# A change to a kernel

A Trainium2 kernel in raw Bass. Each change is traced through the code before it is run; then its result is given, and at the end why.

## The inputs

The reference program's inputs, by name, type and shape:

~~~text
L0_attn_query: float32 [1, 1024, 256]
L0_attn_w_q: float32 [256, 2048]
L0_attn_b_q: float32 [2048]
L0_attn_w_k: float32 [256, 2048]
L0_attn_b_k: float32 [2048]
L0_attn_w_v: float32 [256, 2048]
L0_attn_b_v: float32 [2048]
L0_attn_w_o: float32 [2048, 256]
L0_attn_b_o: float32 [256]
L0_ffn_gate_w: float32 [32, 256]
L0_ffn_gate_bias: float32 [32]
L0_ffn_w1: float32 [32, 256, 128]
L0_ffn_w2: float32 [32, 128, 256]
L0_ffn_w3: float32 [32, 256, 128]
L0_ffn_shared_gate: float32 [256, 256]
L0_ffn_shared_up: float32 [256, 256]
L0_ffn_shared_down: float32 [256, 256]
L0_c: float32 [1, 256]
L0_wmod: float32 [256, 1536]
L1_attn_Wqkv_w: float32 [4096, 256]
L1_attn_Wqkv_b: float32 [4096]
L1_attn_lambda_q1: float32 [128]
L1_attn_lambda_k1: float32 [128]
L1_attn_lambda_q2: float32 [128]
L1_attn_lambda_k2: float32 [128]
L1_attn_subln_w: float32 [256]
L1_attn_out_w: float32 [256, 2048]
L1_attn_out_b: float32 [256]
L1_ffn_gate_w: float32 [704, 256]
L1_ffn_up_w: float32 [704, 256]
L1_ffn_down_w: float32 [256, 704]
L1_ffn_gate_s: float32 [704]
L1_ffn_up_s: float32 [704]
L1_ffn_down_s: float32 [256]
L1_c: float32 [1, 256]
L1_wmod: float32 [256, 1536]
L2_attn_Wq: float32 [256, 256]
L2_attn_bq: float32 [256]
L2_attn_Wk: float32 [256, 256]
L2_attn_bk: float32 [256]
L2_attn_Wv: float32 [256, 256]
L2_attn_bv: float32 [256]
L2_attn_Wo: float32 [256, 256]
L2_attn_bo: float32 [256]
L2_ffn_w_gate: float32 [1024, 256]
L2_ffn_w_up: float32 [1024, 256]
L2_ffn_w_down: float32 [256, 1024]
L2_c: float32 [1, 256]
L2_wmod: float32 [256, 1536]
L3_attn_W_in: float32 [256, 256]
L3_attn_b_in: float32 [256]
L3_attn_W_gx: float32 [8, 32, 16]
L3_attn_b_gx: float32 [8, 16]
L3_attn_W_ga: float32 [8, 32, 16]
L3_attn_b_ga: float32 [8, 16]
L3_attn_a_real: float32 [128]
L3_attn_a_imag: float32 [128]
L3_attn_W_out: float32 [256, 256]
L3_attn_b_out: float32 [256]
L3_ffn_W_base: float32 [256, 256]
L3_ffn_b_base: float32 [256]
L3_ffn_router_W: float32 [8, 256]
L3_ffn_A: float32 [8, 16, 256]
L3_ffn_Bw: float32 [8, 256, 16]
L3_c: float32 [1, 256]
L3_wmod: float32 [256, 1536]
~~~

## The kernel

This version passes the check below. Parts that the changes do not touch are left out, as marked.

~~~python
from contextlib import ExitStack
import numpy as np
import concourse.bass as bass
from concourse import mybir
F32 = mybir.dt.float32
BF16 = mybir.dt.bfloat16
U32 = mybir.dt.uint32
I32 = mybir.dt.int32
ALU = mybir.AluOpType
ACT = mybir.ActivationFunctionType
AX_X = mybir.AxisListType.X
P = 128
# ... lines 13 to 22 left out
def carve(base, *shapes):
    at, parts = 0, []
    for shape in shapes:
# ... lines 26 to 30 left out
        elif len(shape) == 3:
# ... lines 32 to 34 left out
class Core:
    def __init__(self, nc, ctx):
        self.nc = nc
        self.ctx = ctx
        self.taken = {}
        sb, ps = self.sb, self.psum
        self.ps = ps("acc", [P, 8, BANK], F32)
# ... lines 42 to 85 left out
    def sb(self, name, shape, dt, ctx=None):
        return (ctx or self.ctx).enter_context(self.nc.sbuf_tensor(self.unique(name), shape, dt))
    def psum(self, name, shape, dt):
        return self.ctx.enter_context(self.nc.psum_tensor(name, shape, dt))
    def sem(self, name, ctx=None):
        return (ctx or self.ctx).enter_context(self.nc.semaphore(self.unique(name)))
# ... lines 92 to 95 left out
        self.core, self.n, self.s = core, n, core.norm_sems
        self.layer, self.which = divmod(n, 2)
# ... lines 98 to 100 left out
        core, s = self.core, self.s
# ... lines 102 to 107 left out
        core, s = self.core, self.s
# ... lines 109 to 112 left out
        core, s = self.core, self.s
# ... lines 114 to 117 left out
        core, s = self.core, self.s
# ... lines 119 to 125 left out
        core, s = self.core, self.s
# ... lines 127 to 136 left out
        self.core, self.layer, self.s = core, layer, core.norm_sems
# ... lines 138 to 143 left out
        core, s, cols, rows = self.core, self.s, self.cols, self.rows
# ... lines 145 to 159 left out
        core, s = self.core, self.s
# ... lines 161 to 164 left out
        core, s, cols = self.core, self.s, self.cols
# ... lines 166 to 170 left out
        core, s, rows = self.core, self.s, self.rows
        before = 5 * self.layer
# ... lines 173 to 179 left out
        dve.wait_ge(s["gate"], before + 3)
        dve.tensor_scalar(gate, gate, 0.25, None, ALU.max).then_inc(s["gate"], 1)
        dve.wait_ge(s["gate"], before + 4)
        dve.scalar_tensor_tensor(out=gate, in0=core.sgn[:], scalar=-1.0, in1=gate, op0=ALU.add, op1=ALU.mult).then_inc(s["gate"], 1)
    def load_next(self, sp, A):
        if self.layer + 1 < LAYERS:
            sp.wait_ge(self.s["rows"], self.layer + 1)
            sp.dma_start(self.core.wmod[:], A[f"wmod{self.layer + 1}"]).then_inc(self.core.s_wmod, 16)
def start(core, A):
    nc = core.nc
    norm = Norm(core, 0)
    mod = Modulation(core, 0, 4, 5)
# ... lines 192 to 198 stand in the diff
            sp.dma_start(core.x[:], A["x"]).then_inc(core.s_x, 16)
            sp.dma_start(core.wmod[:], A["wmod0"]).then_inc(core.s_wmod, 16)
            core.load_early(sp, A, 0)
            mod.load_next(sp, A)
        @block.gpsimd
        def _(pool):
            pool.memset(core.half_neg[:], -0.5).then_inc(s_const, 1)
            pool.memset(core.eps[:], LN_EPS).then_inc(s_const, 1)
            pool.memset(core.ident[:], 0.0).then_inc(s_const, 1)
            pool.memset(core.ident_bf[:], 0.0).then_inc(s_const, 1)
            pool.memset(core.causal_bf[:], 0.0).then_inc(s_const, 1)
            pool.wait_ge(s_const, 5)
# ... lines 211 to 243 left out
def attention_l0(core, A, norm):
# ... lines 245 to 249 left out
    x, ht, ps = core.x, core.ht, core.ps
# ... lines 251 to 253 left out
    before = [sum(chunks[:s]) for s in range(STEPS + 1)]
# ... lines 255 to 258 left out
    GROUPS = {3: (0, 1, "q0"), 4: (1, 1, "k1"), 5: (2, 1, "q1"), 6: (3, 1, "v0"), 7: (4, 1, "v1"),
# ... lines 260 to 262 left out
    FIRST = ((0, "k0"), (0, "q0"), (0, "k1"), (0, "q1"), (0, "v0"), (0, "v1"), (1, "k0"))
    NG, NF = len(GROUPS), len(FIRST)
    with ExitStack() as ctx:
# ... lines 266 to 278 left out
        bias_loaded = core.sem("bias_loaded", ctx)
        wo_loaded = core.sem("wo_loaded", ctx)
        projected = core.sem("projected", ctx)
        kept = core.sem("kept", ctx)
        scored = core.sem("scored", ctx)
        maxed = core.sem("maxed", ctx)
        exped = core.sem("exped", ctx)
        inverted = core.sem("inverted", ctx)
        normed = core.sem("normed", ctx)
        turned = core.sem("turned", ctx)
        turned_kept = core.sem("turned_kept", ctx)
        valued = core.sem("valued", ctx)
        att_kept = core.sem("att_kept", ctx)
# ... lines 292 to 302 stand in the diff
            sp.dma_start(wo[:], A["l0_wo"]).then_inc(wo_loaded, 16)
            sp.dma_start(bo[:], A["l0_bo"].to_broadcast([P, D])).then_inc(wo_loaded, 16)
            sp.wait_ge(projected, NF - 1)
            sp.dma_start(w[0][:], A["l0_wqkv"][2]).then_inc(w_sem[0], 16)
            with sp.Fori(0, PAIRS - 2) as p:
                sp.wait_ge(projected, p * NG + NF + index_of[1, "v1"] + 1)
                sp.dma_start(w[1][:], A["l0_wqkv"][bass.ds(2 * p + 3, 1)].rearrange("a p n -> (a p) n")).then_inc(w_sem[1], 16)
                sp.wait_ge(projected, p * NG + NF + index_of[0, "v1"] + 1)
                sp.dma_start(w[0][:], A["l0_wqkv"][bass.ds(2 * p + 4, 1)].rearrange("a p n -> (a p) n")).then_inc(w_sem[0], 16)
            sp.wait_ge(projected, (PAIRS - 2) * NG + NF + index_of[1, "v1"] + 1)
            sp.dma_start(w[1][:], A["l0_wqkv"][HEADS - 1]).then_inc(w_sem[1], 16)
            sp.wait_ge(att_kept, 4 * PAIRS + 1)
            core.load_arena(sp, A, 0)
# ... lines 316 to 323 stand in the diff
                        last = pe.matmul(W, w[b][:, (part * KT + k) * HD:(part * KT + k + 1) * HD], ht[:, k, c * BANK:c * BANK + BANK],
                                         start=(k == 0), stop=(k == KT - 1))
                else:
                    for j in range(4):
                        t = (4 * c + j) * P
                        for k in range(KT):
                            last = pe.matmul(W[:, j * P:j * P + P], ht[:, k, t:t + P], w[b][:, (part * KT + k) * HD:(part * KT + k + 1) * HD],
                                             start=(k == 0), stop=(k == KT - 1))
                last.then_inc(projected, 1)
            def scores(p, s):
                b, i = (s // TILES) % 2, s % TILES
                pe.wait_ge(exped, STEPS * p + s - 2 + 1 + CREDIT)
                n = causal_blocks(i) * P
# ... lines 337 to 351 left out
            def values(p, s):
# ... lines 353 to 355 left out
                for j in range(causal_blocks(i)):
                    if j % 4 == 0:
                        pe.wait_ge(turned_kept, PER_PAIR * p + before[s] + j // 4 + 1 + CREDIT)
                    last = pe.matmul(V[:, (i % 4) * P:(i % 4) * P + P], v[b][:, j, :], probs_t[:, s % 2, j, :],
                                     start=(j == 0), stop=(j == causal_blocks(i) - 1))
                last.then_inc(valued, 1)
            def pair(p, is_last):
                for s in range(1, STEPS + (not is_last)):
                    if s == TILES:
                        pe.wait_ge(kept, NG * p + NF + index_of[1, "q1"] + 1)
                    if s == STEPS:
                        pe.wait_ge(kept, NG * p + NF + index_of[0, "q1"] + 1)
                    scores(p, s)
                    transposes(p, s - 1)
                    if s in GROUPS and not (is_last and s >= TILES):
# ... lines 371 to 375 left out
                        group(b, what, NG * p + NF + j)
                    if s - 1 == 0:
                        pe.wait_ge(kept, NG * p + NF - 1)
                    if s - 1 == TILES:
                        pe.wait_ge(kept, NG * p + NF + index_of[1, "v1"] + 1)
# ... lines 381 to 384 left out
            for n, (b, what) in enumerate(FIRST):
                group(b, what, n)
                if n == 5:
                    pe.wait_ge(kept, 4)
# ... lines 389 to 395 left out
            pe.wait_ge(att_kept, 4 * PAIRS + 1)
            for i in range(TILES):
                if i >= 2:
                    pe.wait_ge(added, i - 1)
                for h in range(HEADS):
                    last = pe.matmul(S[i % 2][:, 0:D], att[:, h, i * P:i * P + P], wo[:, h, :],
                                     start=(h == 0), stop=(h == HEADS - 1))
                last.then_inc(outed, 1)
                if i >= 1:
                    norm.turn(pe, i - 1, T)
            norm.turn(pe, TILES - 1, T)
        @block.scalar
        def _(act):
# ... lines 409 to 414 stand in the diff
                                   ACT.Copy).then_inc(kept, 1)
                else:
                    act.activation(kt[b][:, c * BANK:c * BANK + BANK], W, ACT.Identity,
                                   bias=w[b][:, BIAS_K:BIAS_K + 1]).then_inc(kept, 1)
            def exps(p, s):
                n = causal_blocks(s % TILES) * P
                act.wait_ge(maxed, STEPS * p + s + 1)
                act.wait_ge(turned, turned_by(p, s - 2))
                act.activation(probs[:, s % 2, 0:n], S[s % 2][:, 0:n], ACT.Exp, bias=nmax[:, s % 2:s % 2 + 1],
                               accum_out=rsum[:, s % 2:s % 2 + 1]).then_inc(exped, 1)
            def pair(p, is_last):
                for s in range(1, STEPS + (not is_last)):
                    if s < STEPS:
# ... lines 428 to 430 left out
                    if s in GROUPS and not (is_last and s >= TILES):
                        j, b, what = GROUPS[s]
                        if what[0] != "q":
                            keep(b, what, NG * p + NF + j)
# ... lines 435 to 439 left out
            with act.Fori(0, PAIRS - 1) as p:
                pair(p, False)
            pair(PAIRS - 1, True)
            for i in range(TILES):
                norm.keep(act, i, T)
        @block.gpsimd
        def _(pool):
            for i in range(TILES):
                norm.root(pool, i)
        @block.vector
        def _(dve):
            dve.sem_inc(turned_kept, CREDIT)
# ... lines 452 to 457 stand in the diff
            def keep_att(p, s):
                dve.wait_ge(valued, STEPS * p + s + 1 + CREDIT)
                h, c = 2 * p + s // TILES, (s % TILES) // 4
                dve.tensor_scalar(att[:, bass.ds(h, 1), c * BANK:c * BANK + BANK].rearrange("p a t -> p (a t)"), V,
                                  bias_v[:, bass.ds(h, 1)], None, ALU.add).then_inc(att_kept, 1)
            def maxes(p, s):
                n = causal_blocks(s % TILES) * P
                dve.wait_ge(scored, STEPS * p + s + 1)
                dve.tensor_reduce(nmax[:, s % 2:s % 2 + 1], S[s % 2][:, 0:n], AX_X, ALU.max,
                                  negate=True).then_inc(maxed, 1)
            def scale_rows(p, s):
                n = causal_blocks(s % TILES) * P
# ... lines 470 to 484 left out
            def pair(p, is_last):
                for s in range(1, STEPS + (not is_last)):
# ... lines 487 to 490 left out
                    if s in GROUPS and GROUPS[s][2][0] == "q" and not (is_last and s >= TILES):
                        keep_q(GROUPS[s][1], GROUPS[s][2], NG * p + NF + GROUPS[s][0])
# ... lines 493 to 523 left out
EXPERTS, TOP, GROUPS_OF, TOP_GROUPS, GROUP = 32, 4, 4, 2, 8
# ... lines 525 to 531 left out
def moe(core, A, norm):
    nc = core.nc
    x, xn, ht, ps = core.x, core.xn, core.ht, core.ps
    with ExitStack() as moe_ctx:
# ... lines 536 to 540 left out
        picked = core.sb("picked", [P, TILES * TOP, D], F32, moe_ctx)
        wexp = [core.sb(f"wexp{r}", [P, 2 * 2 * KT * FFN + 2 * D], F32, moe_ctx) for r in range(RING)]
        loaded = [core.sem(f"e_loaded{r}", moe_ctx) for r in range(RING)]
        route(core, A, slots_in, idx, wk, shared, picked, wexp, loaded)
        experts(core, A, slots_in, slots_out, wexp, loaded)
        combine(core, slots_out, idx, wk, shared, picked, norm)
def route(core, A, slots_in, idx, wk, shared, picked, wexp, loaded):
    nc = core.nc
    x, xn, ht, ps = core.x, core.xn, core.ht, core.ps
    with ExitStack() as ctx:
# ... lines 551 to 581 left out
        zeroed = core.sem("zeroed", ctx)
        gated = core.sem("r_gated", ctx)
        sigmoid_done = core.sem("sigmoid_done", ctx)
        step = core.sem("route_step", ctx)
        chosen_done = core.sem("chosen_done", ctx)
        placed = core.sem("placed", ctx)
        idx_done = core.sem("idx_done", ctx)
        scattered = core.sem("scattered", ctx)
        upped = core.sem("upped", ctx)
        silued = core.sem("silued", ctx)
        hid_done = core.sem("hid_done", ctx)
        downed = core.sem("downed", ctx)
        shared_done = core.sem("shared_done", ctx)
# ... lines 595 to 601 stand in the diff
            for r in range(RING):
                sp.dma_start(wexp[r][:], A["l0_wexp"][r]).then_inc(loaded[r], 16)
            sp.wait_ge(const_done, 6)
            for q in range(4):
                sp.dma_start(slots_in.rearrange("(q p r) d -> q p (r d)", q=4, p=P)[q], zero[:]).then_inc(zeroed, 16)
            mod.load_next(sp, A)
            sp.wait_ge(zeroed, 64)
        @block.gpsimd
        def _(pool):
            pool.memset(zero[:], 0.0).then_inc(const_done, 1)
            pool.memset(earlier[:], 1.0).then_inc(const_done, 1)
            pool.memset(ones_bf[:], 1.0).then_inc(const_done, 1)
            pool.iota(iota_e[:], pattern=[[1, EXPERTS]], base=0, channel_multiplier=0,
                      allow_small_or_imprecise_dtypes=True).then_inc(const_done, 1)
            pool.memset(gsum[:], PAD).then_inc(const_done, 1)
            pool.wait_ge(const_done, 5)
            pool.affine_select(out=earlier[:], in_=earlier[:], compare_op=ALU.is_gt, fill=0.0, base=0,
                               pattern=[[1, P]], channel_multiplier=-1).then_inc(const_done, 1)
            pool.memset(picked[:], 0.0)
            pool.wait_ge(zeroed, 64)
            pool.wait_ge(idx_done, 1)
            for i in range(TILES):
                for k in range(TOP):
                    j = i * TOP + k
                    pool.indirect_dma_start(out=slots_in, out_offset=bass.IndirectOffsetOnAxis(ap=idx[:, j:j + 1], axis=0),
                                            in_=xn[:, i, :], in_offset=None, bounds_check=SLOTS - 1,
                                            oob_is_err=False).then_inc(scattered, 16)
            pool.wait_ge(scattered, 16 * TILES * TOP)
        @block.tensor
        def _(pe):
            pe.wait_ge(core.arena_in, 16)
            for i in range(TILES):
                for k in range(KT):
                    last = pe.matmul(logits[:, i * EXPERTS:(i + 1) * EXPERTS], ht[:, k, i * P:i * P + P], gw[:, k, :],
                                     start=(k == 0), stop=(k == KT - 1))
# ... lines 637 to 680 left out
        def _(dve):
# ... lines 682 to 740 left out
                hidden(n)
            dve.wait_ge(placed, 1)
            for i in range(TILES):
                last = dve.tensor_tensor(prod[:, i, :, :], hot[:, i, :, :], where[:, i:i + 1, :].to_broadcast([P, TOP, EXPERTS]), ALU.mult)
            after(last)
            after(dve.tensor_reduce(pos4[:].rearrange("p t k -> p (t k)"), prod3, AX_X, ALU.add))
            after(dve.scalar_tensor_tensor(out=slot[:], in0=eidf[:], scalar=float(CAP), in1=pos4[:], op0=ALU.mult, op1=ALU.add))
            after(dve.tensor_scalar(late[:], pos4[:], float(CAP), DROPPED, ALU.is_ge, ALU.mult))
            dve.tensor_tensor(idx[:], slot[:].rearrange("p t k -> p (t k)"), late[:].rearrange("p t k -> p (t k)"), ALU.add).then_inc(idx_done, 1)
            after(dve.tensor_scalar(early[:], pos4[:], float(CAP), None, ALU.is_lt))
            dve.tensor_tensor(wk[:], s4[:].rearrange("p t k -> p (t k)"), early[:].rearrange("p t k -> p (t k)"), ALU.mult)
            mod.keep_cols(dve)
            mod.keep_rows(dve)
            for n in range(2, KT * CHUNKS):
                hidden(n)
def experts(core, A, slots_in, slots_out, wexp, loaded):
    nc = core.nc
    ps = core.ps
    PAIRS = EXPERTS // 2
    ROUNDS = PAIRS // RING
    with ExitStack() as ctx:
        rows = [core.sb(f"rows{r}", [P, D], F32, ctx) for r in range(RING)]
        w13, w2 = zip(*(carve(wexp[r], (4, KT, FFN), (2, D)) for r in range(RING)))
        bt = [core.sb(f"bt{r}", [P, KT, P], F32, ctx) for r in range(2)]
        sil = [core.sb(f"sil{r}", [P, P], F32, ctx) for r in range(2)]
        hid = [core.sb(f"ehid{r}", [P, P], F32, ctx) for r in range(2)]
        res = [core.sb(f"res{r}", [P, D], F32, ctx) for r in range(RING)]
        rows_loaded = [core.sem(f"rows_loaded{r}", ctx) for r in range(RING)]
        turned = core.sem("e_turned", ctx)
        bt_kept = core.sem("bt_kept", ctx)
        upped = core.sem("e_upped", ctx)
        silued = core.sem("e_silued", ctx)
        hid_done = core.sem("e_hid", ctx)
        downed = core.sem("e_downed", ctx)
        res_kept = core.sem("res_kept", ctx)
        stored = [core.sem(f"e_stored{r}", ctx) for r in range(RING)]
        in_rows = slots_in.rearrange("(q p) d -> q p d", p=P)
        out_rows = slots_out.rearrange("(q p) d -> q p d", p=P)
        T = [ps[:, b, 0:D].rearrange("p (k t) -> p k t", k=KT) for b in range(2)]
# ... lines 780 to 786 stand in the diff
                for r in range(RING):
                    q = bass.ds(g * RING + RING + r, 1)
                    sp.wait_ge(downed, RING * g + r + 1 + CREDIT)
                    sp.dma_start(wexp[r][:], A["l0_wexp"][q].rearrange("a p n -> (a p) n")).then_inc(loaded[r], 16)
        @block.tensor
        def _(pe):
            pe.sem_inc(downed, CREDIT)
            pe.sem_inc(upped, CREDIT)
            def turn(g, r):
                q = RING * g + r
                pe.wait_ge(rows_loaded[r], 16 * (g + 1))
                pe.wait_ge(bt_kept, q - 2 + 1 + CREDIT)
                for k in range(KT):
# ... lines 800 to 820 left out
            def round_(g, is_last):
                for r in range(RING):
                    if r + 1 < RING:
                        turn(g, r + 1)
                    elif not is_last:
# ... lines 826 to 835 left out
        def _(act):
# ... lines 837 to 850 left out
            def round_(g, is_last):
                for r in range(RING):
                    if r + 1 < RING:
                        keep_turned(g, r + 1)
                    elif not is_last:
# ... lines 856 to 890 left out
        @block.gpsimd
        def _(pool):
            with pool.Fori(0, ROUNDS) as g:
                for r in range(RING):
                    q = g * RING + r
                    pool.wait_ge(res_kept, q + 1 + CREDIT)
                    pool.dma_start(out_rows[bass.ds(q, 1)].rearrange("a p n -> (a p) n"), res[r][:]).then_inc(stored[r], 16)
            for r in range(RING):
                pool.wait_ge(stored[r], 16 * ROUNDS)
def combine(core, slots_out, idx, wk, shared, picked, norm):
    nc = core.nc
    with ExitStack() as ctx:
        gathered = [core.sem(f"gathered{i}", ctx) for i in range(TILES // 2)]
# ... lines 904 to 910 stand in the diff
                if i >= LAG:
                    norm.root(pool, i - LAG)
                for k in range(TOP):
                    j = i * TOP + k
                    pool.indirect_dma_start(out=picked[:, j, :], out_offset=None, in_=slots_out,
                                            in_offset=bass.IndirectOffsetOnAxis(ap=idx[:, j:j + 1], axis=0),
                                            bounds_check=SLOTS - 1, oob_is_err=False).then_inc(gathered[i // 2], 16)
            for i in range(TILES - LAG, TILES):
                norm.root(pool, i)
        @block.tensor
        def _(pe):
            for i in range(TILES):
                norm.turn(pe, i, banks)
# ... lines 924 to 928 left out
        def _(dve):
            n = 0
            for i in range(TILES):
                if i % 2 == 0:
                    dve.wait_ge(gathered[i // 2], 2 * 16 * TOP)
                for k in range(TOP):
                    j = i * TOP + k
                    dve.scalar_tensor_tensor(out=shared[:, i, :], in0=picked[:, j, :], scalar=wk[:, j:j + 1],
# ... lines 937 to 950 left out
def attention_l1(core, A, norm):
    nc = core.nc
    GROUPS, HD, MAPS = 4, 128, 2
# ... lines 954 to 958 left out
    x, ht, ps = core.x, core.ht, core.ps
# ... lines 960 to 964 left out
    FIRST = [(None, "k", 0, 0), (0, "q", 0, 0), (None, "k", 0, 1), (0, "q", 0, 1), (0, "q", 1, 0), (0, "q", 1, 1),
             (None, "v", 0, 0)]
    NF = len(FIRST)
# ... lines 968 to 983 left out
    with ExitStack() as ctx:
# ... lines 985 to 1001 left out
        on = core.sb("on", [P, 2, VD], F32, ctx)
# ... lines 1003 to 1017 left out
        kept = core.sem("kept", ctx)
# ... lines 1019 to 1024 left out
        turned_kept = core.sem("turned_kept", ctx)
        valued = core.sem("valued", ctx)
        o_kept = core.sem("o_kept", ctx)
        squared = core.sem("squared", ctx)
        meaned = core.sem("meaned", ctx)
        rms_done = core.sem("rms_done", ctx)
        on_done = core.sem("on_done", ctx)
        outed = core.sem("outed", ctx)
        added = core.sem("added", ctx)
        bo_gated = core.sem("bo_gated", ctx)
        CREDIT = 2
        TURN_CREDIT = 6
        S = [ps[:, 0:2, :].rearrange("p a b -> p (a b)"), ps[:, 2:4, :].rearrange("p a b -> p (a b)")]
# ... lines 1038 to 1045 stand in the diff
            return NT * g + turn_index[kind, t, c]
        @block.sync
        def _(sp):
            def load(dst, name, g, sem):
                if isinstance(g, int):
                    sp.dma_start(dst[:], A[name][g]).then_inc(sem, 16)
                else:
                    sp.dma_start(dst[:], A[name][bass.ds(g, 1)].rearrange("a p n -> (a p) n")).then_inc(sem, 16)
            load(wq[1], "l1_wq", 1, q_loaded[1])
            sp.dma_start(osq[:].rearrange("p a b -> p (a b)"), A["l1_lambda"].to_broadcast([P, 4 * HD])).then_inc(lam_loaded, 16)
            sp.dma_start(subln[:], A["l1_subln"]).then_inc(lam_loaded, 16)
            sp.dma_start(wo[:], A["l1_wo"]).then_inc(wo_loaded, 16)
            sp.dma_start(bo[:], A["l1_bo"].to_broadcast([P, D])).then_inc(wo_loaded, 16)
            sp.wait_ge(kept, NF - 1)
            load(wq[0], "l1_wq", 2, q_loaded[0])
            with sp.Fori(0, GROUPS - 2) as g:
                sp.wait_ge(kept, order(g, 5, PLAN[5][0]) + 1)
                load(wkv, "l1_wkv", g + 1, kv_loaded)
                sp.wait_ge(kept, order(g, 8, PLAN[8][0]) + 1)
                load(wq[1], "l1_wq", 2 * g + 3, q_loaded[1])
                sp.wait_ge(kept, order(g, 12, PLAN[12][0]) + 1)
                load(wq[0], "l1_wq", 2 * g + 4, q_loaded[0])
            g = GROUPS - 2
            sp.wait_ge(kept, order(g, 5, PLAN[5][0]) + 1)
            load(wkv, "l1_wkv", g + 1, kv_loaded)
            sp.wait_ge(kept, order(g, 8, PLAN[8][0]) + 1)
            load(wq[1], "l1_wq", 2 * g + 3, q_loaded[1])
            sp.wait_ge(turned_kept, NT * GROUPS + CREDIT)
            core.load_arena(sp, A, 1)
        @block.tensor
# ... lines 1076 to 1083 stand in the diff
                        for kk in range(KT):
                            at = (MAPS * KT * HD) + kk * VD
                            last = pe.matmul(W[:, j * VD:(j + 1) * VD], ht[:, kk, t:t + P], wkv[:, at:at + VD],
                                             start=(kk == 0), stop=(kk == KT - 1))
                else:
                    w = wkv if part == "k" else wq[b]
                    for kk in range(KT):
                        at = (m * KT + kk) * HD
                        last = pe.matmul(W, w[:, at:at + HD], ht[:, kk, c * BANK:c * BANK + BANK],
                                         start=(kk == 0), stop=(kk == KT - 1))
                last.then_inc(projected, 1)
            def scores(g, s, m):
                b, i = (s // TILES) % 2, s % TILES
# ... lines 1097 to 1103 left out
            def turn(g, t):
                pe.wait_ge(mixed_done, STEPS * g + t + 1 + CREDIT)
                for c in range(chunks[t]):
                    n = turn_no(g, "p", t, c)
                    bank = turn_index["p", t, c] % 2
                    pe.wait_ge(turned_kept, n - 2 + 1 + CREDIT)
                    for j in range(4 * c, min(4 * c + 4, causal_blocks(t % TILES))):
                        last = pe.transpose(T[bank][:, (j % 4) * P:(j % 4) * P + P], mixed[:, t % 2, j * P:j * P + P],
                                            core.ident[:])
                    last.then_inc(turned, 1)
            def turn_out(g, t):
                n = turn_no(g, "o", t, 0)
                bank = turn_index["o", t, 0] % 2
                pe.wait_ge(on_done, STEPS * g + t + 1 + CREDIT)
                pe.wait_ge(turned_kept, n - 2 + 1 + CREDIT)
                for j in range(KT):
                    last = pe.transpose(T[bank][:, j * P:j * P + P], on[:, t % 2, j * P:j * P + P], core.ident[:])
# ... lines 1121 to 1129 left out
            def kv_group(g, is_last):
                for s in range(1, STEPS):
                    if s in (8, 12):
                        c = (s - 8) // 4
                        at = 6 if c == 0 else 8
                        pe.wait_ge(kept, order(g, at, PLAN[at][-1]) + 1)
                    if s == 4:
                        pe.wait_ge(kept, order(g, 3, PLAN[3][0]) + 1)
# ... lines 1138 to 1148 left out
                    if s - 1 == 0:
                        pe.wait_ge(kept, NG * g + NF)
                    if s - 1 in (2, 4, 6):
                        at = {2: 1, 4: 4, 6: 5}[s - 1]
                        pe.wait_ge(kept, order(g, at, PLAN[at][0]) + 1)
# ... lines 1154 to 1163 left out
                if not is_last:
                    pe.wait_ge(kept, order(g, 16, PLAN[16][1]) + 1)
# ... lines 1166 to 1172 left out
            for n, what in enumerate(FIRST):
# ... lines 1174 to 1176 left out
                if n == 4:
                    pe.wait_ge(kept, 4)
# ... lines 1179 to 1189 left out
                    last = pe.matmul(S[i % 2][:, 0:D], att[:, h, i * P:i * P + P], wo[:, h, :],
                                     start=(h == 0), stop=(h == 2 * GROUPS * KT - 1))
                last.then_inc(outed, 1)
                if i >= 1:
                    norm.turn(pe, i - 1, T)
            norm.turn(pe, TILES - 1, T)
        @block.scalar
        def _(act):
            act.sem_inc(exped, CREDIT)
            act.sem_inc(o_kept, 1)
            act.wait_ge(lam_step, 2)
            act.activation(lam[:, 2:4], lam[:, 0:2], ACT.Exp).then_inc(lam_exp, 1)
# ... lines 1202 to 1207 stand in the diff
                n = causal_blocks(s % TILES) * P
                act.wait_ge(maxed, MICRO * g + MAPS * s + m + 1)
                act.wait_ge(mixed_done, STEPS * g + s - 2 + 1 + CREDIT)
                act.activation(ex[:, s % 2, m, 0:n], S[m][:, 0:n], ACT.Exp, bias=nmax[:, s % 2, m:m + 1],
                               accum_out=rsum[:, s % 2, m:m + 1]).then_inc(exped, 1)
            def keep_o(g, t):
                act.wait_ge(valued, STEPS * g + t + 1 + CREDIT)
                act.wait_ge(on_done, STEPS * g + t - 2 + 1 + CREDIT)
                act.activation(o[:, t % 2, :], O, ACT.Copy).then_inc(o_kept, 1)
                act.wait_ge(o_kept, STEPS * g + t + 1 + 1)
                act.activation(osq[:, t % 2, :], o[:, t % 2, :], ACT.Square, scale=float(VD) ** -0.5,
                               accum_out=ssq[:, t % 2:t % 2 + 1]).then_inc(squared, 1)
# ... lines 1220 to 1262 left out
        def _(dve):
            dve.sem_inc(turned_kept, CREDIT)
            dve.sem_inc(mixed_done, CREDIT)
            dve.sem_inc(on_done, CREDIT)
            dve.wait_ge(lam_loaded, 32)
            for j in range(2):
                dve.tensor_tensor_reduce(out=lam_rows[:, 2 * j, :], in0=lam_rows[:, 2 * j, :], in1=lam_rows[:, 2 * j + 1, :],
                                         scale=1.0, scalar=0.0, op0=ALU.mult, op1=ALU.add,
                                         accum_out=lam[:, j:j + 1]).then_inc(lam_step, 1)
            dve.wait_ge(lam_exp, 1)
            dve.tensor_tensor(lam[:, 4:5], lam[:, 3:4], lam[:, 2:3], ALU.subtract).then_inc(lam_step, 1)
            dve.wait_ge(lam_step, 3)
            dve.tensor_scalar(lam[:, 5:6], lam[:, 4:5], -LAMBDA_INIT, None, ALU.add).then_inc(lam_step, 1)
            dve.wait_ge(lam_step, 4)
# ... lines 1277 to 1282 stand in the diff
                                      ALU.add, ALU.mult).then_inc(kept, 1)
                else:
                    dve.tensor_tensor(v[:, 2 * c:2 * c + 2, :], W.rearrange("p (t d) -> p t d", t=2),
                                      wkv[:, KV_BIAS + MAPS:].rearrange("p (a d) -> p a d", a=1).to_broadcast([P, 2, VD]),
                                      ALU.add).then_inc(kept, 1)
            def maxes(g, s):
                n = causal_blocks(s % TILES) * P
                for m in range(MAPS):
                    dve.wait_ge(scored, MICRO * g + MAPS * s + m + 1)
                    dve.tensor_reduce(nmax[:, s % 2, m:m + 1], S[m][:, 0:n], AX_X, ALU.max,
                                      negate=True).then_inc(maxed, 1)
            def turned_by(g, kind, t):
                if t >= 0:
# ... lines 1296 to 1364 left out
def swiglu(core, A, hidden, scaled, run, units_before, norm):
    nc = core.nc
    x, ht, ps = core.x, core.ht, core.ps
    sizes = [min(P, hidden - f) for f in range(0, hidden, P)]
    NF = len(sizes)
    TILES_BEFORE = TILES * run
    UNITS = [(c, f) for c in range(CHUNKS) for f in range(NF)]
    with ExitStack() as ctx:
        wg, wu, wd, *scales_of = carve(core.arena, (KT, hidden), (KT, hidden), (NF, D), *scaled * [(2, NF), (D,)])
        if scaled:
            scales, down_s = scales_of
        gate_row = core.sb("gate_row", [P, D], F32, ctx)
        sil = core.sb("sil", [P, 2, BANK], F32, ctx)
        hid = core.sb("hid", [P, CHUNKS, NF, BANK], F32, ctx)
        gated = core.sb("gated", [P, 2, D], F32, ctx)
        s = core.ffn_sems
# ... lines 1381 to 1387 stand in the diff
            mod.load_next(sp, A)
        @block.tensor
        def _(pe):
            def up(n):
                c, f = UNITS[n]
                m = sizes[f]
                if n >= 2:
                    pe.wait_ge(s["hid_done"], units_before + n - 1)
                for part, w in enumerate((wg, wu)):
                    for k in range(KT):
                        last = pe.matmul(ps[0:m, 2 * (n % 2) + part, :], w[:, k, f * P:f * P + m],
                                         ht[:, k, c * BANK:c * BANK + BANK], start=(k == 0), stop=(k == KT - 1))
                last.then_inc(s["upped"], 1)
            def down(c):
                pe.wait_ge(s["hid_done"], units_before + NF * (c + 1))
                for j in range(4):
# ... lines 1404 to 1406 left out
                    for f in range(NF):
                        m = sizes[f]
                        last = pe.matmul(OUT[i % 2], hid[0:m, c, f, j * P:j * P + P], wd[0:m, f, :],
                                         start=(f == 0), stop=(f == NF - 1))
# ... lines 1411 to 1416 left out
            for n in range(len(UNITS)):
                up(n)
                if n == NF + 1:
# ... lines 1420 to 1441 left out
        def _(dve):
# ... lines 1443 to 1473 left out
            for n in range(len(UNITS)):
                hidden_unit(n)
                if n == NF + 1:
# ... lines 1477 to 1484 left out
def attention_l2(core, A, norm):
# ... lines 1486 to 1490 left out
    x, ht, ps = core.x, core.ht, core.ps
    with ExitStack() as ctx:
# ... lines 1493 to 1508 left out
        kept = core.sem("kept", ctx)
# ... lines 1510 to 1514 left out
        normed = core.sem("normed", ctx)
        turned = core.sem("turned", ctx)
        turned_kept = core.sem("turned_kept", ctx)
        valued = core.sem("valued", ctx)
        att_kept = core.sem("att_kept", ctx)
        outed = core.sem("outed", ctx)
        gated_done = core.sem("gated_done", ctx)
        bo_done = core.sem("bo_done", ctx)
        CREDIT = 2
        TURN_CREDIT = 4
        S = [ps[:, 0:2, :].rearrange("p a b -> p (a b)"), ps[:, 2:4, :].rearrange("p a b -> p (a b)")]
        T = [ps[:, 4, :], ps[:, 5, :]]
# ... lines 1527 to 1533 stand in the diff
            sp.dma_start(bo[:], A["l2_bo"].to_broadcast([P, D])).then_inc(wo_loaded, 16)
            core.load_arena(sp, A, 2)
        @block.tensor
        def _(pe):
            pe.sem_inc(valued, CREDIT)
            pe.sem_inc(turned, TURN_CREDIT)
            pe.sem_inc(outed, 1)
            pe.wait_ge(core.early_in, 48)
            for n, (part, m, c) in enumerate(GROUPS):
                if n >= 4:
                    pe.wait_ge(kept, n - 3)
                W = ps[:, 4 + n % 4, :]
                if part < 2:
                    for k in range(KT):
                        last = pe.matmul(W, w[:, part, k, m * P:m * P + P], ht[:, k, c * BANK:c * BANK + BANK],
                                         start=(k == 0), stop=(k == KT - 1))
                else:
                    for j in range(2):
                        t = (2 * m + j) * P
                        for k in range(KT):
                            last = pe.matmul(W[:, j * D:j * D + D], ht[:, k, t:t + P], w[:, part, k, :],
                                             start=(k == 0), stop=(k == KT - 1))
                last.then_inc(projected, 1)
            pe.wait_ge(kept, len(GROUPS))
# ... lines 1558 to 1575 left out
            def values(g, u):
# ... lines 1577 to 1580 left out
                for j in range(TILES):
                    if j % 4 == 0:
                        pe.wait_ge(turned_kept, 2 * (STEPS * g + u) + j // 4 + 1 + CREDIT)
                    last = pe.matmul(V[r:r + HD, h // 2, :], v[:, j, h * HD:h * HD + HD], probs_t[:, u % 2, j, :],
# ... lines 1585 to 1609 left out
        def _(act):
            act.sem_inc(exped, CREDIT)
            act.wait_ge(core.early_in, 48)
            for n, (part, m, c) in enumerate(GROUPS):
# ... lines 1614 to 1616 left out
                act.wait_ge(kept, n)
                W = ps[:, 4 + n % 4, :]
                if part == 1:
                    act.activation(kt[:, m, c * BANK:c * BANK + BANK], W, ACT.Identity,
                                   bias=bias[:, 1, m:m + 1]).then_inc(kept, 1)
                else:
                    act.activation(v[:, 2 * m:2 * m + 2, :], W.rearrange("p (t d) -> p t d", t=2),
                                   ACT.Copy).then_inc(kept, 1)
# ... lines 1625 to 1629 left out
            def keep_att(g, t):
                act.wait_ge(valued, STEPS * g + HEADS * (t + 1) + CREDIT)
                act.wait_ge(outed, 2 * g + t - 1 + 1)
                for k in range(KT):
                    last = act.activation(att[:, t, k, :], V[:, k, :], ACT.Identity, bias=bias[:, 2, k:k + 1])
# ... lines 1635 to 1653 left out
        def _(dve):
# ... lines 1655 to 1657 left out
            for n, (part, m, c) in enumerate(GROUPS):
# ... lines 1659 to 1661 left out
                if n > 0:
                    dve.wait_ge(kept, n)
                dve.tensor_scalar(qt[:, m, c * BANK:c * BANK + BANK], ps[:, 4 + n % 4, :], bias[:, 0, m:m + 1], SCALE,
                                  ALU.add, ALU.mult).then_inc(kept, 1)
# ... lines 1666 to 1670 left out
            dve.wait_ge(kept, len(GROUPS))
            def copy_q(g, t):
                tile = 2 * g + t
                at = slice(tile * P, tile * P + P) if isinstance(g, int) else bass.ds(tile * P, P)
# ... lines 1675 to 1691 left out
            def add(g, t):
# ... lines 1693 to 1696 left out
                at = slice(tile, tile + 1) if isinstance(g, int) else bass.ds(tile, 1)
# ... lines 1698 to 1732 left out
def recurrence_l3(core, A, norm):
    nc = core.nc
    x, ht, ps = core.x, core.ht, core.ps
    FRAMES = TOKENS // FRAME
    with ExitStack() as ctx:
# ... lines 1738 to 1774 left out
        kept = core.sem("r_kept", ctx)
        gates = core.sem("r_gates", ctx)
        gated_act = core.sem("r_gated_act", ctx)
        step = core.sem("r_step", ctx)
        c_ready = core.sem("r_c_ready", ctx)
        a_exp = core.sem("r_a_exp", ctx)
        decayed = core.sem("r_decayed", ctx)
        angle = core.sem("r_angle", ctx)
        waved = core.sem("r_waved", ctx)
        squared = core.sem("r_squared", ctx)
        rooted = core.sem("r_rooted", ctx)
        half_done = core.sem("r_half", ctx)
        ready = core.sem("r_ready", ctx)
        keep_done = core.sem("r_keep", ctx)
        outed = core.sem("r_outed", ctx)
# ... lines 1790 to 1796 stand in the diff
            sp.dma_start(b_out[:], A["l3_bout"].to_broadcast([P, D])).then_inc(out_loaded, 16)
            core.load_arena(sp, A, 3)
        @block.gpsimd
        def _(pool):
            pool.memset(keep[:], 1.0).then_inc(keep_done, 1)
            pool.wait_ge(keep_done, 1)
            pool.memset(keep[:].rearrange("p (f n) -> p f n", n=FRAME)[:, :, 0:1], 0.0).then_inc(keep_done, 1)
            pool.memset(ones[:], 1.0).then_inc(keep_done, 1)
            pool.memset(base[:], 0.0).then_inc(keep_done, 1)
            for i in range(TILES):
                norm.root(pool, i)
        @block.tensor
        def _(pe):
# ... lines 1810 to 1816 left out
            pe.wait_ge(kept, KT)
# ... lines 1818 to 1836 left out
        def _(act):
            for m in range(KT):
                act.wait_ge(projected, 2 * m + 2)
                act.activation(xh[:, m, :], ps[:, 2 * m:2 * m + 2, :].rearrange("p a b -> p (a b)"), ACT.Identity,
                               bias=cols[:, m:m + 1]).then_inc(kept, 1)
# ... lines 1842 to 1946 left out
def lora_l3(core, A):
    nc = core.nc
    x, ht, ps = core.x, core.ht, core.ps
    E, R = 8, 16
    SCALING = 32.0 / R
    with ExitStack() as ctx:
# ... lines 1953 to 1956 left out
        which = core.sb("which", [P, TILES, 8], U32, ctx)
        which_f = core.sb("which_f", [P, TILES], F32, ctx)
        hot = core.sb("hot", [P, TILES, E], F32, ctx)
        picked = core.sb("l_picked", [P, TILES, P], F32, ctx)
        inner = core.sb("inner", [P, TILES, P], F32, ctx)
        gated = core.sb("gated", [P, 2, D], F32, ctx)
        iota_done = core.sem("iota_done", ctx)
        routed = core.sem("routed", ctx)
        step = core.sem("l_step", ctx)
        picked_done = core.sem("picked_done", ctx)
        turned = core.sem("l_turned", ctx)
        inner_kept = core.sem("inner_kept", ctx)
        outed = core.sem("l_outed", ctx)
# ... lines 1970 to 1976 stand in the diff
                      allow_small_or_imprecise_dtypes=True).then_inc(iota_done, 1)
        @block.tensor
        def _(pe):
            pe.wait_ge(core.arena_in, 64)
            for i in range(TILES):
                for k in range(KT):
                    last = pe.matmul(IN[i], ht[:, k, i * P:i * P + P], w_a[:, k, :], start=(k == 0), stop=(k == KT - 1))
                if i % 3 == 2 or i == TILES - 1:
                    last.then_inc(routed, 1)
            for i in range(TILES):
                pe.wait_ge(picked_done, i + 1)
                if i >= 2:
                    pe.wait_ge(inner_kept, i - 1)
                pe.transpose(ps[:, 3 + i % 2, 0:P], picked[:, i, :], core.ident[:]).then_inc(turned, 1)
# ... lines 1991 to 2004 left out
        def _(dve):
# ... lines 2006 to 2025 left out
            for i in range(TILES):
                dve.tensor_tensor(picked[:, i, :].rearrange("p (e r) -> p e r", e=E),
# ... lines 2028 to 2097 left out
    return np.broadcast_to(row.reshape(1, -1), (P, row.size))
def rows_by_partition(w):
    return w.reshape(-1, P, w.shape[1]).transpose(1, 0, 2)
def adaln_stack(nc, A, out):
    attention = (attention_l0, attention_l1, attention_l2, recurrence_l3)
    ffn = (moe, ffn_l1, ffn_l2)
    with ExitStack() as ctx:
        core = Core(nc, ctx)
        start(core, A)
        for layer in range(LAYERS):
            core.use_layer(layer)
            attention[layer](core, A, Norm(core, 2 * layer + 1))
            if layer + 1 < LAYERS:
# ... lines 2111 to 2117 stand in the diff
                sp.wait_ge(core.s_x, 32)
def kernel(**inputs):
    import concourse.bacc as bacc
    from concourse.bass_utils import run_bass_kernel_spmd
    nc = bacc.Bacc("TRN2", target_bir_lowering=False, num_devices=1)
    arrays = {f"in_{name}": array for name, array in pack(inputs).items()}
    A = {name[3:]: nc.dram_tensor(name, array.shape, mybir.dt.from_np(array.dtype), kind="ExternalInput").ap()
         for name, array in arrays.items()}
    out = nc.dram_tensor("out", (1, TOKENS, D), F32, kind="ExternalOutput").ap()
    adaln_stack(nc, A, out)
    r = run_bass_kernel_spmd(nc, [arrays], core_ids=[0])
    return r.results[0]["out"]
~~~

## The check

Each version is built for the chip and then run in the instruction-level simulator with its race detector on. The run must end, and the outputs must be finite and agree with the reference within bounds. A version can fail by a data race, a semaphore race, a deadlock, NaN or inf, wrong values, a read of memory that it has not written, or a refusal by the build. The simulator fills memory that was never written with NaN and refuses most reads of bytes that still belong to an earlier tile. The race detector takes semaphore waits and drains, with what follows from them, as order. Queue order serves between TensorE's matmuls and transposes, except in the row-tile case below; on another engine it does not order a compute instruction's write after an earlier compute instruction's read, whatever the distance. It also counts as data races, when nothing orders them, two engines on one PSUM bank and 32-partition quadrant, reads included; two matmuls from different row tiles of one tiling mode into one bank and quadrant; and two Pool instructions in which different Q7 cores both read or both write the same 16 partitions, the cores being counted from each operand's start partition. A wait on an engine's compute instruction covers its earlier compute instructions. Most reads of SBUF or PSUM bytes last written under another tensor's name are refused, padding included.

## Change 1, to the kernel above

~~~diff
--- before.py
+++ after.py
@@ -192,7 +192,7 @@
     banks = [core.ps[:, b, :] for b in range(2)]
     with ExitStack() as ctx:
         s_const = core.sem("s_const", ctx)
-        block = ctx.enter_context(nc.Block())
+        block = ctx.enter_context(nc.Block(no_gpsimd_drain=True))
         @block.sync
         def _(sp):
             sp.dma_start(core.craw[:], A["cond"]).then_inc(core.s_wmod, 16)
@@ -292,11 +292,13 @@
         outed = core.sem("outed", ctx)
         added = core.sem("added", ctx)
         bo_gated = core.sem("bo_gated", ctx)
-        block = ctx.enter_context(nc.Block())
+        block = ctx.enter_context(nc.Block(no_gpsimd_drain=True))
         S = [ps[:, 0:2, :].rearrange("p a b -> p (a b)"), ps[:, 2:4, :].rearrange("p a b -> p (a b)")]
         T = [ps[:, 4, :], ps[:, 5, :]]
         V = ps[:, 6, :]
         W = ps[:, 7, :]
+        def bank(n):
+            return V if isinstance(n, int) and n < NF and (NF - 1 - n) % 2 == 1 else W
         @block.sync
         def _(sp):
             sp.dma_start(bias_v[:], A["l0_bv"]).then_inc(bias_loaded, 16)
@@ -316,8 +318,11 @@
         @block.tensor
         def _(pe):
             def group(b, what, n):
-                if not isinstance(n, int) or n > 0:
+                if not isinstance(n, int) or n >= NF:
                     pe.wait_ge(kept, n)
+                elif n >= 2:
+                    pe.wait_ge(kept, n - 1)
+                W = bank(n)
                 part, c = "qkv".index(what[0]), int(what[1])
                 if part < 2:
                     for k in range(KT):
@@ -409,6 +414,9 @@
             act.sem_inc(exped, CREDIT)
             def keep(b, what, n):
                 act.wait_ge(projected, n + 1)
+                if isinstance(n, int) and 0 < n < NF:
+                    act.wait_ge(kept, n)
+                W = bank(n)
                 c = int(what[1])
                 if what[0] == "v":
                     act.activation(v[b][:, 4 * c:4 * c + 4, :], W.rearrange("p (t d) -> p t d", t=4),
@@ -452,6 +460,9 @@
             dve.sem_inc(att_kept, 1)
             def keep_q(b, what, n):
                 dve.wait_ge(projected, n + 1)
+                if isinstance(n, int) and 0 < n < NF:
+                    dve.wait_ge(kept, n)
+                W = bank(n)
                 c = int(what[1])
                 dve.tensor_scalar(qt[b][:, c * BANK:c * BANK + BANK], W, w[b][:, BIAS_Q:BIAS_Q + 1], SCALE,
                                   ALU.add, ALU.mult).then_inc(kept, 1)
@@ -595,7 +606,7 @@
         logits = ps[:, 0, 0:TILES * EXPERTS]
         where = ps[:, 1, 0:TILES * EXPERTS].rearrange("p (t e) -> p t e", t=TILES)
         mod = Modulation(core, 1, 6, 7)
-        block = ctx.enter_context(nc.Block())
+        block = ctx.enter_context(nc.Block(no_gpsimd_drain=True))
         @block.sync
         def _(sp):
             core.load_early(sp, A, 1)
@@ -780,7 +791,7 @@
         U = [ps[:, 2 + b, 0:2 * P].rearrange("p (w t) -> p w t", w=2) for b in range(2)]
         O = [ps[:, 4 + b, 0:D] for b in range(2)]
         CREDIT = 2
-        block = ctx.enter_context(nc.Block())
+        block = ctx.enter_context(nc.Block(no_gpsimd_drain=True))
         @block.sync
         def _(sp):
             with sp.Fori(0, ROUNDS - 1) as g:
@@ -904,7 +915,7 @@
         step = core.sem("c_step", ctx)
         banks = [core.ps[:, b, :] for b in range(2)]
         LAG = 4
-        block = ctx.enter_context(nc.Block())
+        block = ctx.enter_context(nc.Block(no_gpsimd_drain=True))
         @block.gpsimd
         def _(pool):
             for i in range(TILES):
@@ -1038,8 +1049,10 @@
         T = [ps[:, 4, :], ps[:, 5, :]]
         O = ps[:, 6, 0:VD]
         W = ps[:, 7, :]
+        def bank(n):
+            return ps[:, 6, :] if isinstance(n, int) and n < NF and (NF - 1 - n) % 2 == 1 else W
         MICRO = STEPS * MAPS
-        block = ctx.enter_context(nc.Block())
+        block = ctx.enter_context(nc.Block(no_gpsimd_drain=True))
         def order(g, s, what):
             return NG * g + NF + number[s, what]
         def turn_no(g, kind, t, c):
@@ -1076,8 +1089,11 @@
         def _(pe):
             def group(what, n):
                 b, part, c, m = what
-                if not isinstance(n, int) or n > 0:
+                if not isinstance(n, int) or n >= NF:
                     pe.wait_ge(kept, n)
+                elif n >= 2:
+                    pe.wait_ge(kept, n - 1)
+                W = bank(n)
                 if part == "v":
                     for j in range(2):
                         t = (2 * c + j) * P
@@ -1202,6 +1218,9 @@
             def keep_k(what, n):
                 b, part, c, m = what
                 act.wait_ge(projected, n + 1)
+                if isinstance(n, int) and 0 < n < NF:
+                    act.wait_ge(kept, n)
+                W = bank(n)
                 act.activation(k[m][:, c * BANK:c * BANK + BANK], W, ACT.Identity,
                                bias=wkv[:, KV_BIAS + m:KV_BIAS + m + 1]).then_inc(kept, 1)
             def exps(g, s, m):
@@ -1277,6 +1296,9 @@
             def keep(what, n):
                 b, part, c, m = what
                 dve.wait_ge(projected, n + 1)
+                if isinstance(n, int) and 0 < n < NF:
+                    dve.wait_ge(kept, n)
+                W = bank(n)
                 if part == "q":
                     dve.tensor_scalar(q[b][m][:, c * BANK:c * BANK + BANK], W,
                                       wq[b][:, MAPS * KT * HD + m:MAPS * KT * HD + m + 1], SCALE,
@@ -1381,7 +1403,7 @@
         mod = Modulation(core, norm.layer, 6, 7)
         OUT = [ps[:, b, 0:D] for b in (4, 5)]
         turn_banks = [ps[:, b, :] for b in (6, 7)]
-        block = ctx.enter_context(nc.Block())
+        block = ctx.enter_context(nc.Block(no_gpsimd_drain=True))
         @block.sync
         def _(sp):
             core.load_early(sp, A, norm.layer)
@@ -1527,7 +1549,7 @@
         V = ps[:, 6, 0:KT * P].rearrange("p (k q) -> p k q", k=KT)
         O = ps[:, 7, 0:D]
         GROUPS = [(part, m, c) for m in range(KT) for c in range(CHUNKS) for part in (0, 1)] + [(2, c, 0) for c in range(4)]
-        block = ctx.enter_context(nc.Block())
+        block = ctx.enter_context(nc.Block(no_gpsimd_drain=True))
         @block.sync
         def _(sp):
             sp.dma_start(wo[:], A["l2_wo"]).then_inc(wo_loaded, 16)
@@ -1790,7 +1812,7 @@
         added = core.sem("r_added", ctx)
         bo_done = core.sem("r_bo", ctx)
         turn_banks = [ps[:, b, :] for b in (4, 5)]
-        block = ctx.enter_context(nc.Block())
+        block = ctx.enter_context(nc.Block(no_gpsimd_drain=True))
         @block.sync
         def _(sp):
             sp.dma_start(w_out[:], A["l3_wout"]).then_inc(out_loaded, 16)
@@ -1970,7 +1992,7 @@
         added = core.sem("l_added", ctx)
         bo_done = core.sem("l_bo", ctx)
         IN = [ps[:, i // 3, (i % 3) * (P + E):(i % 3 + 1) * (P + E)] for i in range(TILES)]
-        block = ctx.enter_context(nc.Block())
+        block = ctx.enter_context(nc.Block(no_gpsimd_drain=True))
         @block.gpsimd
         def _(pool):
             pool.iota(iota[:], pattern=[[1, E]], base=0, channel_multiplier=0,
@@ -2111,7 +2133,7 @@
                 ffn[layer](core, A, Norm(core, 2 * layer + 2))
             else:
                 lora_l3(core, A)
-        with nc.Block() as block:
+        with nc.Block(no_gpsimd_drain=True) as block:
             @block.sync
             def _(sp):
                 sp.dma_start(out.rearrange("a (t p) d -> p (a t) d", p=P), core.x[:]).then_inc(core.s_x, 16)
~~~

### Trace

1. Diff, in order.
 - `start`, the six plain blocks from `route` to `recurrence_l3`, `lora_l3` and the closing block: `nc.Block()` becomes `nc.Block(no_gpsimd_drain=True)`. No buffer changes.
 - `attention_l0`: the same flag. A new `bank(n)` picks V (bank 6) or W (bank 7). PE `group` waits `kept >= n-1` for 2 <= n < 7. Act `keep` and DVE `keep_q` gain `wait_ge(kept, n)` for 0 < n < 7. Each uses `W = bank(n)`.
 - `attention_l1`: the same flag and the same three edits, with bank 6 taken whole (`ps[:, 6, :]`) beside `O = ps[:, 6, 0:VD]`.

2. `bank` values. NF = 7 in both attentions, so `(6 - n) % 2 == 1` holds for n = 1, 3, 5 (bank 6). n = 0, 2, 4, 6 take bank 7. Inside a Fori, n is an expression and takes W. In the peeled last pair n is an integer of at least 7 and also takes W. PE, Act and DVE compute the same function of the same n. `W` is assigned in each function before it is used, and `bank` inside l1's `turn` is a separate local.

3. Is a bank overwritten before it is read, in l0? Group 0 goes to bank 7 and group 1 to bank 6, with no wait. Group 2 (bank 7) waits `kept >= 1`; group 3 (bank 6) `>= 2`; group 4 `>= 3`; group 5 `>= 4`; group 6 `>= 5`. That is a proof only if count m means keeps 0..m-1.

4. Is `kept` really ordered, given that two engines increment it? FIRST is k0 (Act), q0 (DVE), k1 (Act), q1 (DVE), v0, v1, then (1,k0), all Act. Keep 1 waits `kept >= 1`, which only keep 0 can give, because every later keep waits for a higher count. Keep 2 waits 2, and so on up to keep 6 waiting 6. The chain is strict, so `kept >= n-1` means that keep n-2, the previous reader of the bank, has finished. No two increments can meet one wait in different orders.

5. The seam at n = 7. PE `group` takes the first branch, `n >= NF`, and waits `kept >= 7`. Keep 6, the last reader of bank 7, is then done. Keep 7 has no kept wait, but it waits `projected >= 8`, which follows that PE wait. In a middle trip (n = NG*p + NF + j) the same pair of waits alternates one by one. The last pair behaves the same way with integers.

6. Does `values` write V while keep 5 is still reading bank 6? In `pair`, `if s - 1 == 0: pe.wait_ge(kept, NG * p + NF - 1)` gives `kept >= 6` for p = 0, so keep 5 is complete. It stands with the waits ahead of the values step. The values call itself is in a left-out line.

7. SP reloads w[0] after `sp.wait_ge(projected, NF - 1)`, that is 6. Formerly group 5 had waited `kept >= 5`. Now it has waited only 4. Which keeps read w[0]? Keeps 0 and 2 read `BIAS_K`, and keeps 1 and 3 read `BIAS_Q`. `kept >= 4` covers exactly 0..3. Keeps 4 and 5 are v parts, done by `ACT.Copy` with no column of w. The matmuls of groups 0..5 are covered by projected = 6. The margin is zero, but it holds.

8. Early scores in l0. After group 5 comes `pe.wait_ge(kept, 4)`, which means k0, q0, k1 and q1 are in SBUF. The scores write banks 0 to 3, apart from 6 and 7. The wait keeps its meaning because of step 4.

9. l1, by hand. Act keeps 0 and 2 (k), DVE keeps 1, 3, 4, 5 (q) and 6 (v). The chain is the same: keep 1 waits 1, keep 2 waits 2, keep 3 waits 3. Group 6 (v) uses bank 7 after `kept >= 5`, so keep 4 has finished. PE's `wait_ge(kept, 4)` at n == 4 still names keeps 0..3.

10. O against group 5 in l1. Keep 5 reads all 512 columns of bank 6. The wait at `s - 1 == 0` is `kept >= NG * g + NF`, 7 for g = 0, so that read has ended. SP's reload of wq[0] waits `kept >= NF - 1` = 6, hence every q keep and its matmuls are done.

11. Deadlock? Keep n needs projected n+1 and kept n. Group n needs at most kept n-1. Each arrow points to a smaller n. On Act, keep 2 waits for DVE's keep 1, which needs only group 1 and keep 0. l1's lambda prelude on Act and DVE uses lam_step and lam_exp and needs no projection. No cycle appears in the printed lines. The exact placing of the early `exps` and `maxes` is left out.

12. Legality. ScalarE and VectorE read fp32 PSUM from banks 6 and 7 as they did before from 7. Each matmul group stays in one 2 KiB bank, and its `start` clears only that bank's bits. Two open groups never share a bank.

13. Removed Pool drain: which Pool work lacks a semaphore? In `route`, const_done 6 is awaited by SP and covers zero, earlier, ones_bf, iota_e and gsum. The scatters are awaited with `16 * TILES * TOP`. In `experts`, `stored[r]` is awaited up to 16*ROUNDS. In `recurrence_l3` the memsets increment keep_done. In `lora_l3` the iota increments iota_done. Consumers of the last two, and of the tail of `start`, are in left-out lines.

14. One exception: `pool.memset(picked[:], 0.0)` has no increment, and `combine` later gathers into picked. Does anything order that write before the DMA write? Between them stand 32 scatters (TILES = 8, TOP = 4) issued by Pool. The Trainium skill's GPSIMD page says that each Q7 core finishes its share before starting its next instruction, but also that consecutive Pool instructions are no barrier between cores. The scatters are Pool-issued instructions after the memset, and Pool waits for all 32 completions. Under the check, a wait on an engine's compute instruction covers its earlier compute instructions. If a Pool-issued DMA counts as such an instruction, this closes the pair.

15. The block ends between them also matter. An all-engine barrier is described as drain and wait across five engines, but what the flag leaves of it for Pool is not printed. So step 14 closes only by the scattered wait or by the barrier's remains. It stays the open risk.

16. Weighing. The PSUM rotation is closed everywhere by the ordered `kept` chain, the w[0] reload by `kept >= 4`, and bank 6's hand-over by the waits of 6 and 7. The riskiest new access is the gather into picked after the unsignalled memset. The line closing it is `pool.wait_ge(scattered, 16 * TILES * TOP)`. The forecast is a pass; a data race on picked is the main alternative.

Verdict before the run: it passes the check (chance of passing: 66 in 100).

### Result

The version failed with a data race.

~~~text
RaceCondition: Single-core race (core 0)
WRITE(picked) without proper synchronization with prior op WRITE(picked) which is Pool instruction #36, but this WRITE is only synchronized with Pool instructions through #35. The current op is SDMA packets on SWDGE queue 0 (qPoolDynamic) engines 0,1,2,3,4,5,6,7,8,9,10,11,12,13,14,15 (#48 on engine 0).
Prior Instruction I-2215 :  PL Memset out=[dt.float32@picked_set:[[8192, 128], [1, 8192]]] mode=Const constant=0 
Current Instruction I-3138 :  PL DMACopy out=[dt.float32@picked_set:[[8192, 128], [1, 256]]] in=[dt.float32@slots_out_set:[[256, 2048], [1, 256]], dt.uint32@idx_set:[[32, 128], [1, 1]], R[Pool_val_2047_3136]] queue=qPoolDynamic mode=Copy oob_is_err=False cce_op=AluOpType.bypass single_packet=False ant_dge_precooked=False  update:S[gathered0]+=16
~~~

## Why change 1 failed

Another version passed the same check. Against the failing version:

~~~diff
--- before.py
+++ after.py
@@ -628,7 +628,6 @@
             pool.wait_ge(const_done, 5)
             pool.affine_select(out=earlier[:], in_=earlier[:], compare_op=ALU.is_gt, fill=0.0, base=0,
                                pattern=[[1, P]], channel_multiplier=-1).then_inc(const_done, 1)
-            pool.memset(picked[:], 0.0)
             pool.wait_ge(zeroed, 64)
             pool.wait_ge(idx_done, 1)
             for i in range(TILES):
@@ -764,6 +763,7 @@
             mod.keep_rows(dve)
             for n in range(2, KT * CHUNKS):
                 hidden(n)
+            dve.memset(picked[:], 0.0)
 def experts(core, A, slots_in, slots_out, wexp, loaded):
     nc = core.nc
     ps = core.ps
~~~

`pool.memset(picked[:], 0.0)` has no `then_inc`, and no other Pool compute instruction stands between it and the first gather, so no semaphore reports its completion before that gather. In the passing kernel the drain of GpSimd at the end of `route`'s plain `nc.Block()` ordered it. Change 1 passes `no_gpsimd_drain=True`, which takes that drain away.

In `combine`, gathers write `picked[:, j, :]` through SWDGE. The message names the pair: memset I-2215, Pool instruction #36, against gather I-3138, synchronized only through #35. #35 is likely the `affine_select`, the last Pool instruction before the memset with a `then_inc`.

The deciding rule is read from the code and the message together: `scattered` is incremented by the scatters' SDMA packets, and since the gather counts as synchronized only through #35, waiting on them orders no earlier Pool compute instruction. The GPSIMD skill page agrees in part: completion gates only what waits on the instruction's own semaphore.

The repair deletes the Pool memset and adds `dve.memset(picked[:], 0.0)`. It has no increment either. What orders it is likely the Vector engine's drain at the block's end, which the flag's name leaves in place. That is a cure, not a silenced check.

Whether on a chip a memset could still be running after the whole `experts` block is not run.

The trace in hindsight. Step 14 found the very pair, then closed it with `pool.wait_ge(scattered, 16 * TILES * TOP)`, on the condition "If a Pool-issued DMA counts as such an instruction". That condition was never tested. The increment sits on `indirect_dma_start`, so SDMA engines post it when data lands. The check's rule speaks of a wait on an engine's compute instruction. Step 14 had itself quoted that consecutive Pool instructions are no barrier between cores, and that warning should have stopped the closing.

Step 15 leaned on a barrier of "drain and wait across five engines". That describes Tile's loop back edge, and the flag names the drain being removed. Step 16 then repeated step 14's closing line, ranked the pair as the main alternative, but forecast a pass.

The other printed compute instructions in `route`'s Pool program would have shown it: four memsets and an iota, then the `affine_select`, all count on `const_done`. The memset of `picked` alone counts on nothing.

The PSUM rotation steps, 2 to 10, hold on a recount. Step 11 is wrong in two details: from n = 7 on, group n waits for `kept` n, not at most n-1, and keep n depends on group n, which is not a smaller n; neither makes a cycle.

To carry over. When a change drops an engine's drain at a block's end, list that engine's compute instructions, first those without a `then_inc`, and find for each a later wait on that engine's own completion or an explicit drain. A wait on a DMA the engine issued does not serve.
